# A change to a kernel

A Trainium2 kernel in Tile. Each change is traced through the code before it is run; then its result is given, and at the end why.

## The inputs

From the reference program:

~~~python
kernel_name = 'mk_hybrid_d1_jaxref_r8_52dbc0'
~~~

The reference program's inputs, by name, type and shape:

~~~text
L0_attn_a_x: float32 [4, 1024, 128]
L0_attn_a_Wq: float32 [128, 128]
L0_attn_a_Wk: float32 [128, 128]
L0_attn_a_Wv: float32 [128, 128]
L0_attn_a_Wo: float32 [128, 128]
L0_attn_b_ln_g: float32 [128]
L0_attn_b_ln_b: float32 [128]
L0_attn_b_W_in: float32 [128, 512]
L0_attn_b_conv_w: float32 [256, 4]
L0_attn_b_conv_b: float32 [256]
L0_attn_b_W_xp: float32 [256, 40]
L0_attn_b_W_dt: float32 [8, 256]
L0_attn_b_b_dt: float32 [256]
L0_attn_b_A_log: float32 [256, 16]
L0_attn_b_D_param: float32 [256]
L0_attn_b_W_out: float32 [256, 128]
L0_attn_b_res_scale: float32 [1]
L0_ffn_k0: bool [256, 512]
L0_ffn_k1: bool [512, 512]
L0_ffn_k2: bool [512, 128]
L0_ffn_s0: float32 []
L0_ffn_s1: float32 []
L0_ffn_s2: float32 []
~~~

## The kernel

This version passes the check below. Parts that the changes do not touch are left out, as marked.

~~~python
from contextlib import ExitStack, contextmanager
from itertools import chain
import concourse.bass as bass
import concourse.tile as tile
from concourse import bass_utils, mybir
from concourse._compat import with_exitstack
F32 = mybir.dt.float32
BF16 = mybir.dt.bfloat16
I32 = mybir.dt.int32
U8 = mybir.dt.uint8
F32R = mybir.dt.float32r
AF = mybir.ActivationFunctionType
ALU = mybir.AluOpType
AX = mybir.AxisListType
PSUM = bass.MemoryType.PSUM
P = 128
B, T, C = 4, 1024, 128
NP = B // 2
R = 64
NT = T // R
H, HD = 16, 8
W = 32
# ... lines 23 to 25 left out
FF = 512
E, N, DC, DR = 256, 16, 4, 8
NH = E // P
CH = 512
@with_exitstack
def hybrid_kernel(ctx: ExitStack, tc: tile.TileContext, x, Wq, Wk, Wv, Wo, ln_g, ln_b, W_in, conv_w,
# ... lines 32 to 34 left out
    class InOrder:
        def __init__(self, engine):
            self.engine = engine
# ... lines 38 to 42 left out
    ve, te, sc, gp = (InOrder(e) for e in (nc.vector, nc.tensor, nc.scalar, nc.gpsimd))
    const = ctx.enter_context(tc.tile_pool(name="const", bufs=1))
    xpool = ctx.enter_context(tc.tile_pool(name="xpool", bufs=1))
    small = ctx.enter_context(tc.tile_pool(name="small", bufs=4))
    dram = ctx.enter_context(tc.tile_pool(name="dram", bufs=1, space=bass.MemoryType.DRAM))
    pools = []
    def bank(name):
        return pools[-1].tile([P, CH], F32, tag="ps", name=name)
    @contextmanager
    def banks(n):
        with tc.tile_pool(name=f"psum{len(pools)}", bufs=n, space=PSUM) as pool:
            pools.append(pool)
            yield
            pools.pop()
    xs = []
    for bp in range(NP):
# ... lines 59 to 61 left out
        for bp in range(NP):
# ... lines 63 to 69 left out
    ident = const.tile([P, P], F32, name="ident")
# ... lines 71 to 73 left out
    spread = const.tile([P, N, P], BF16, name="spread")
    def tables():
        with tc.tile_pool(name="setup", bufs=1) as setup:
# ... lines 77 to 104 left out
    def ln_stats(src, name):
        st = small.tile([P, 4, 6], F32, tag="st", name=f"st_{name}")
        mv = small.tile([P, 4, 2], F32, tag="mv", name=f"mv_{name}")
        for i in range(4):
            ve.bn_stats(st[:, i, :], src[:, i, :])
            ve.bn_aggr(mv[:, i, :], st[:, i, :])
        rs = small.tile([P, 4], F32, tag="rs", name=f"rs_{name}")
        gp.tensor_scalar_add(rs, mv[:, :, 1:2].rearrange("p m o -> p (m o)"), EPS)
        gp.tensor_tensor(rs, rs, minus_half, ALU.pow)
        return mv, rs
    def ln_apply(dst, src, stats, name):
        mv, rs = stats
        nm = small.tile([P, 4], F32, tag="nm", name=f"nm_{name}")
        ve.scalar_tensor_tensor(nm, mv[:, :, 0:1].rearrange("p m o -> p (m o)"), -1.0, rs, ALU.mult, ALU.mult)
        for i in range(4):
            sc.activation(dst[:, i, :], src[:, i, :], AF.Identity, bias=nm[:, i : i + 1], scale=rs[:, i : i + 1])
    def attention(actx):
        wp = actx.enter_context(tc.tile_pool(name="attw", bufs=1))
        ap2 = actx.enter_context(tc.tile_pool(name="att2", bufs=2))
# ... lines 124 to 126 left out
        tiles = [(bp, m) for bp in range(NP) for m in range(NT)]
# ... lines 128 to 144 left out
        def weights_in():
            wt = spare("wt")
            for i in range(4):
                te.transpose(wt[:, i * C : (i + 1) * C], wsrc[i], ident)
            sc.copy(wqkv.rearrange("p i c -> p (i c)"), wt[:, : 3 * C])
            sc.copy(woT, wt[:, 3 * C :])
        rs = wp.tile([P, NP, NT], F32, name="rs_a")
        nm = wp.tile([P, NP, NT], F32, name="nm_a")
        def stats(bp, c):
            ms = slice(4 * c, 4 * c + 4)
            st = small.tile([P, 4, 6], F32, tag="sta", name=f"sta{bp}_{c}", bufs=2)
            mv = small.tile([P, 4, 2], F32, tag="mva", name=f"mva{bp}_{c}", bufs=2)
            for i in range(4):
                ve.bn_stats(st[:, i, :], xs[bp][:, 4 * c + i, :])
                ve.bn_aggr(mv[:, i, :], st[:, i, :])
            sd = small.tile([P, 4], F32, tag="sda", name=f"sda{bp}_{c}", bufs=2)
            sc.activation(sd, mv[:, :, 1:2].rearrange("p m o -> p (m o)"), AF.Sqrt, bias=eps_t)
            ve.reciprocal(rs[:, bp, ms], sd)
            ve.scalar_tensor_tensor(
                nm[:, bp, ms], mv[:, :, 0:1].rearrange("p m o -> p (m o)"), -1.0, rs[:, bp, ms], ALU.mult, ALU.mult
            )
        kv = [ap2.tile([P, NT, 2 * C], F32, name=f"kv{bp}", tag="kv") for bp in range(NP)]
        vS = [ap2.tile([P, C, NT], F32, name=f"vS{bp}", tag="vS") for bp in range(NP)]
        prep = {}
        def prep_steps(cc):
            bp, c = divmod(cc, NT // 4)
            xn = ap2.tile([P, 4, C], F32, name=f"xn{cc}", tag="xn")
            for i in range(4):
                m = 4 * c + i
                sc.activation(
                    xn[:, i, :], xs[bp][:, m, :], AF.Identity, bias=nm[:, bp, m : m + 1], scale=rs[:, bp, m : m + 1]
                )
            tp = spare(f"tp{cc}")
            for i in range(4):
                te.transpose(tp[:, i * P : (i + 1) * P], xn[:, i, :], ident)
            yield
            xnT = ap2.tile([P, CH], F32, name=f"xnT{cc}", tag="xnT")
            sc.copy(xnT, tp)
            pq, pk = spare(f"pq{cc}"), spare(f"pk{cc}")
            te.matmul(pq, wqkv[:, 0, :], xnT, start=True, stop=True)
            te.matmul(pk, wqkv[:, 1, :], xnT, start=True, stop=True)
            def project(i):
                pn = spare(f"pn{cc}_{i}")
                te.matmul(
                    pn[:, : 3 * C], xnT[:, i * P : (i + 1) * P], wqkv.rearrange("p i c -> p (i c)"),
# ... lines 190 to 192 left out
            qs = ap2.tile([P, 4, C], F32, name=f"qs{cc}", tag="qs")
            def keep_rows(i, pn):
                m = 4 * c + i
                sc.copy(qs[:, i], pn[:, :C])
                sc.copy(kv[bp][:, m], pn[:, C : 3 * C])
                sc.copy(vS[bp][:, :, m], pn[:, 2 * C : 3 * C])
            yield
            qT = ap3.tile([P, CH], F32, name=f"qT{cc}", tag="qT")
            sc.copy(qT, pq)
            kT = ap2.tile([P, CH], F32, name=f"kT{cc}", tag="kT")
            sc.copy(kT, pk)
            kx = kxs[cc % 2]
            for h in range(H):
                rows = slice(h * HD, (h + 1) * HD)
                nc.sync.dma_start(kx[rows, :, h % HB, :], kT[rows, :].rearrange("p (t x) -> p t x", t=4))
            for i0 in (0, 2):
                pn = project(i0), project(i0 + 1)
                yield
                keep_rows(i0, pn[0])
                keep_rows(i0 + 1, pn[1])
            vd = dram.tile([4, P, C], F32, name=f"vd{cc}")
            nc.sync.dma_start(vd.rearrange("t p c -> p t c"), kv[bp][:, 4 * c : 4 * c + 4, C:])
            vr = ap2.tile([P, 16, C], F32, name=f"vr{cc}", tag="vr")
# ... lines 216 to 220 left out
        S, E, rdens, win, prods, prodv, ew, psum, outs = ({} for _ in range(9))
        def scores(i):
            bp, m = tiles[i]
            qT, kx, _, _ = prep[i // 4]
# ... lines 225 to 227 left out
            for g in range(4):
                rows = slice(g * W, (g + 1) * W)
                for hf in range(2):
                    ch = slice(hf * 64, hf * 64 + 64)
                    heads = slice(hf * HB, (hf + 1) * HB)
                    q = qT[ch, q0 + g * W : q0 + (g + 1) * W]
                    te.matmul(
                        ps[rows, heads, 0, :], q, kx[ch, i % 4, :, g * W : (g + 1) * W], start=True, stop=True
                    )
                    if g % 2:
                        before = kx[ch, i % 4, :, (g - 1) * W : g * W]
                    elif m:
                        before = before_tile[ch, :, (g + 1) * W : (g + 2) * W]
                    else:
                        continue
                    te.matmul(ps[rows, heads, 1, :], q, before, start=True, stop=True)
            S[i] = ap2.tile([P, H, W + NT], F32, name=f"S{i}", tag="S")
            sc.copy(S[i][:, :, :W], ps[:, :, 0, :])
        def product(i):
            bp, m = tiles[i]
            if m:
                prods[i] = ap3.tile([P, NT - 1, C], F32, name=f"prod{i}", tag="prod")
                gp.tensor_tensor(
                    prods[i][:, :m], kv[bp][:, :m, :C],
                    prep[i // 4][2][:, i % 4 : i % 4 + 1, :].to_broadcast([P, m, C]), ALU.mult,
                )
        def softmax_scores(i):
            bp, m = tiles[i]
            n = W + m
            ps, s = psum.pop(("s", i)), S[i]
            if m:
                ve.copy_predicated(
                    s[:, :, :W], prev_mask.unsqueeze(1).to_broadcast([P, H, W]), ps[:, :, 1, :]
                )
                ve.tensor_reduce(
                    s[:, :, W:n].rearrange("p h m -> p m h"),
                    prods.pop(i)[:, :m].rearrange("p m (h d) -> p m h d", h=H), AX.X, ALU.add,
                )
            else:
                for g in range(4):
                    rows = slice(g * W, (g + 1) * W)
                    data = ps[rows, :, 1, :] if g % 2 else neg[rows].unsqueeze(2).to_broadcast([W, H, W])
                    ve.copy_predicated(
                        s[rows, :, :W], prev_mask[rows].unsqueeze(1).to_broadcast([W, H, W]), data
# ... lines 272 to 274 left out
            ve.tensor_tensor(s[:, :, :n], s[:, :, :n], mx.unsqueeze(2).to_broadcast([P, H, n]), ALU.subtract)
        def softmax_exp(i):
            n = W + tiles[i][1]
            E[i] = ap2.tile([P, H, W + NT], F32, name=f"E{i}", tag="E")
            sc.activation(E[i][:, :, :n], S.pop(i)[:, :, :n], AF.Exp, scale=SCALE)
        def softmax_sum(i):
            bp, m = tiles[i]
            n = W + m
            den = small.tile([P, H], F32, name=f"den{i}", tag="den")
            ve.tensor_reduce(den, E[i][:, :, :n], AX.X, ALU.add)
            rdens[i] = small.tile([P, H], F32, name=f"rden{i}", tag="rden")
            ve.reciprocal(rdens[i], den)
        def normalise(i):
            bp, m = tiles[i]
            n = W + m
            rden = rdens.pop(i)
            win[i] = ap2.tile([P, H, W], F32, name=f"ew{i}", tag="ew")
            gp.tensor_tensor(win[i], E[i][:, :, :W], rden.unsqueeze(2).to_broadcast([P, H, W]), ALU.mult)
            if m:
                er = E[i][:, :, W:n]
                gp.tensor_tensor(er, er, rden.unsqueeze(2).to_broadcast([P, H, m]), ALU.mult)
                prodv[i] = ap3.tile([P, C, NT - 1], F32, name=f"prodv{i}", tag="prod")
                gp.tensor_tensor(
                    prodv[i][:, :, :m].rearrange("p (h d) m -> p h d m", h=H),
                    vS[bp][:, :, :m].rearrange("p (h d) m -> p h d m", h=H),
                    er.unsqueeze(2).to_broadcast([P, H, HD, m]), ALU.mult,
                )
            del E[i]
        def weights(i):
            pt = spare(f"pt{i}")
            e = win.pop(i).rearrange("p h k -> p (h k)")
            for j in range(4):
                te.transpose(pt[:, j * P : (j + 1) * P], e[:, j * P : (j + 1) * P], ident)
            pt3 = pt.rearrange("p (a q) -> p a q", q=W)
            eo = ap2.tile([P, 16, W], F32, name=f"eo{i}", tag="eo")
            ve.tensor_tensor(eo, pt3, own_t.unsqueeze(1).to_broadcast([P, 16, W]), ALU.mult)
            ep = ap2.tile([P, 16, W], F32, name=f"ep{i}", tag="ep")
            if long(i):
                ve.tensor_tensor(ep, pt3, prev_t.unsqueeze(1).to_broadcast([P, 16, W]), ALU.mult)
            else:
                sc.copy(ep.rearrange("p a q -> p (a q)"), pt)
            ew[i] = eo, ep
        def long(i):
            return tiles[i][1] >= NT // 2
        def weights_before(i):
            if not long(i):
                eo, ep = ew[i]
                gp.tensor_sub(ep, ep, eo)
        def strided(i):
            bp, m = tiles[i]
            if m:
                outs[i] = ap2.tile([P, C], F32, name=f"or{i}", tag="or")
                ve.tensor_reduce(outs[i], prodv.pop(i)[:, :, :m], AX.X, ALU.add)
        def spread_values(i):
            vr = prep[i // 4][3]
            for a in range(4):
                rows = slice(a * W, (a + 1) * W)
                src = vr[rows, i % 4 * 4 : i % 4 * 4 + 4].rearrange("k g (j a d) -> k (g j) a d", j=4, d=HD)
                dst = vbs[i % 4][rows].rearrange("k g (j a d) -> k (g j) a d", j=4, d=HD)
                sc.copy(dst[:, :, a], src[:, :, a])
        def values(i):
            bp, m = tiles[i]
            eo, ep = (t.rearrange("p (j g) q -> p j g q", g=4) for t in ew.pop(i))
            vb, before = vbs[i % 4], vbs[(i - 1) % 4]
            pa = spare(f"pa{i}").rearrange("p (g j q) -> p g j q", g=4, j=4)
            for g in range(4):
                te.matmul(pa[:, g], vb[:, g], eo[:, :, g], start=g == 0, stop=False, skip_group_check=True)
            for g in range(4):
                if g % 2 or m:
                    te.matmul(
                        pa[:, g], vb[:, g - 1] if g % 2 else before[:, g + 1], ep[:, :, g],
# ... lines 346 to 348 left out
            for j in range(4):
                rows = slice(j * W, (j + 1) * W)
                sc.copy(oT[rows].rearrange("c (g q) -> c g q", g=4), pa[rows, :, j])
            orT = None
            if m:
                pot = spare(f"pot{i}")
                te.transpose(pot[:, :P], outs.pop(i), ident)
                orT = ap2.tile([P, P], F32, name=f"orT{i}", tag="orT")
                sc.copy(orT, pot[:, :P])
            outs[i] = oT, orT
        def project_out(i):
            bp, m = tiles[i]
            oT, orT = outs.pop(i)
            py = outs[i] = spare(f"py{i}")[:, :C]
            te.matmul(py, oT, woT, start=True, stop=orT is None)
            if orT is not None:
                te.matmul(py, orT, woT, start=False, stop=True)
        def residual(i):
            bp, m = tiles[i]
            ve.tensor_add(xs[bp][:, m, :], xs[bp][:, m, :], outs.pop(i))
        LEAD = 6
        preps = {}
        last = len(tiles)
        for i in range(-LEAD, last + 4):
            def at(k, stage):
                if 0 <= i + k < last:
                    stage(i + k)
            cc, step = divmod(i + LEAD, 4)
            if i < 0 and i + LEAD < NT // 4:
                for bp in range(NP):
                    stats(bp, i + LEAD)
# ... lines 380 to 386 left out
            at(-4, residual)
            at(-3, values)
            at(0, softmax_scores)
            at(1, scores)
            if step == 0 and cc < last // 4:
                preps[cc] = prep_steps(cc)
            for k in list(preps):
                next(preps[k], None)
            at(-2, spread_values)
            at(0, softmax_exp)
            at(-2, strided)
            at(-2, weights_before)
    with ExitStack() as actx:
        keep.append(True)
# ... lines 401 to 422 stand in the diff
                if w.may():
                    w.run()
    fw = ctx.enter_context(tc.tile_pool(name="ffnw", bufs=1))
    fx = ctx.enter_context(tc.tile_pool(name="ffnx", bufs=2))
    with tc.tile_pool(name="kload", bufs=1) as kl:
        k0s = kl.tile([P, 2, FF], U8, name="k0s")
        nc.gpsimd.dma_start(k0s, k0.rearrange("(i p) f -> p i f", p=P))
        k1s = kl.tile([P, 4, FF], U8, name="k1s")
        nc.gpsimd.dma_start(k1s, k1.rearrange("(i p) f -> p i f", p=P))
        k2s = kl.tile([P, 4, C], U8, name="k2s")
        nc.gpsimd.dma_start(k2s, k2.rearrange("(i p) f -> p i f", p=P))
        scal = fw.tile([P, 4], F32, name="scal")
        for i, s in enumerate((s0, s1, s2, res_scale)):
            nc.gpsimd.dma_start(scal[:, i : i + 1], s.partition_broadcast(P))
# ... lines 437 to 440 left out
        ve.tensor_sub(sign, sign, below)
        total = fw.tile([P, 1], F32, name="total")
        ve.tensor_mul(below, scal[:, 0:2], sign)
        ve.tensor_scalar_mul(below, below, 2.0)
        ve.tensor_mul(total, below[:, 0:1], below[:, 1:2])
        ve.tensor_mul(total, total, scal[:, 2:3])
        twice = fw.tile([P, 2], F32, name="twice")
        ve.tensor_scalar_mul(twice, sign, 2.0)
        w0 = fw.tile([P, FF], F32R, name="w0")
        diff = kl.tile([P, FF], F32, name="diff")
        ve.tensor_sub(diff, k0s[:, 0], k0s[:, 1])
        ve.tensor_scalar_mul(w0, diff, twice[:, 0:1])
        w1 = fw.tile([P, 4, FF], F32R, name="w1")
# ... lines 454 to 538 stand in the diff
        return t
    g_t, b_t = vec("ln_g", ln_g, 1), vec("ln_b", ln_b, 1)
    cb_t, bdt_t, dp_t = vec("cb", conv_b, NH), vec("bdt", b_dt, NH), vec("dp", D_param, NH)
    w_in = mw.tile([P, 2 * E], F32, name="w_in")
    nc.sync.dma_start(w_in, W_in)
    cw = mw.tile([P, NH, DC], F32, name="cw")
    nc.gpsimd.dma_start(cw, conv_w.rearrange("(h p) k -> p h k", p=P))
    w_xp = mw.tile([P, NH, 6 * N + DR], F32, name="w_xp")
    xp = W_xp.rearrange("(h p) r -> p h r", p=P)
    for i in range(3):
        nc.gpsimd.dma_start(w_xp[:, :, 2 * N * i : 2 * N * (i + 1)], xp[:, :, DR:])
    nc.gpsimd.dma_start(w_xp[:, :, 6 * N :], xp[:, :, :DR])
    w_dt = mw.tile([6 * N + DR, E], F32, name="w_dt")
    nc.gpsimd.dma_start(w_dt[6 * N :, :], W_dt)
    a_t = mw.tile([P, NH, N], F32, name="a_t")
    nc.gpsimd.dma_start(a_t, A_log.rearrange("(h p) n -> p h n", p=P))
    sc.activation(a_t, a_t, AF.Exp)
    ve.tensor_scalar_mul(a_t, a_t, -1.0)
    w_out = mw.tile([P, NH, C], F32, name="w_out")
    nc.sync.dma_start(w_out, W_out.rearrange("(h p) c -> p h c", p=P))
    conv_d = mw.tile([P, NH, DC, P], F32, name="conv_d")
    skip_d = mw.tile([P, NH, P], F32, name="skip_d")
    for h in range(NH):
# ... lines 562 to 821 stand in the diff
        "L0_attn_b_W_out", "L0_attn_b_res_scale", "L0_ffn_k0", "L0_ffn_k1", "L0_ffn_k2",
        "L0_ffn_s0", "L0_ffn_s1", "L0_ffn_s2"]
def kernel(**inputs):
    import numpy as np
    import concourse.bacc as bacc
    nc = bacc.Bacc("TRN2", target_bir_lowering=False, num_devices=1)
    arrays, args = {}, []
    for name in _INS:
        a = np.ascontiguousarray(inputs[name])
        if a.ndim == 0:
            a = a.reshape(1)
        arrays[f"in_{name}_dram"] = a
        args.append(nc.dram_tensor(f"in_{name}_dram", a.shape, mybir.dt.from_np(a.dtype), kind="ExternalInput").ap())
    args.append(nc.dram_tensor("out_0_dram", (B, T, C), F32, kind="ExternalOutput").ap())
# ... lines 836 to 839 left out
~~~

## The check

Each version is built for the chip and then run in the instruction-level simulator with its race detector on. The run must end, and the outputs must be finite and agree with the reference within bounds. A version can fail by a data race, a semaphore race, a deadlock, NaN or inf, wrong values, a read of memory that it has not written, or a refusal by the build. The simulator fills memory that was never written with NaN and refuses most reads of bytes that still belong to an earlier tile. Tile gives a tile its slot at its first write; tiles of one tag take their slots in the order in which the code first writes them, while other ready work may be reordered; a deadlock over slots is found when the kernel is built.

## Change 1, to the kernel above

~~~diff
--- before.py
+++ after.py
@@ -401,22 +401,19 @@
         attention(actx)
         keep.clear()
     class Piece:
-        def __init__(self, banks=0, evict=False, same=False, ready=None):
-            self.banks, self.evict, self.same, self.ready = banks, evict, same, ready
-    FILL, FILL2, EVICT, NEXT, SAME = Piece(1), Piece(2), Piece(evict=True), Piece(), Piece(same=True)
+        def __init__(self, banks=0, us=0.0, evict=False, same=False, ready=None):
+            self.banks, self.us, self.evict, self.same, self.ready = banks, us, evict, same, ready
+    EVICT, NEXT, SAME = Piece(evict=True), Piece(), Piece(same=True)
+    def fill(us, banks=1):
+        return Piece(banks, us)
     class Work:
-        def __init__(self, pieces, length, first, last):
-            self.pieces, self.length, self.first, self.last = pieces, length, first, last
-            self.done, self.turn = 0, None
+        def __init__(self, pieces):
+            self.pieces = pieces
             self.next = next(pieces, None)
         def run(self):
-            if not self.next.evict:
-                self.done += 1
             self.next = next(self.pieces, None)
         def may(self):
             return self.next is not None and (self.next.ready is None or self.next.ready())
-        def due(self, i):
-            return self.done < self.length * (i + 1 - self.first) / (self.last + 1 - self.first)
     def weave(*works):
         while any(w.next for w in works):
             for w in works:
@@ -454,85 +451,81 @@
         ve.tensor_scalar(w1, k1s, twice[:, 1:2], sign[:, 1:2], ALU.mult, ALU.subtract)
         w2 = fw.tile([P, 4, C], F32R, name="w2")
         ve.tensor_scalar(w2, k2s, 2.0, -1.0, ALU.mult, ALU.add)
-    fed = {}
-    MLP_PIECES = (NT // 4) * 10
-    NORM_PIECES = (NT // 4) * 5
-    PRE_PIECES = 2 * 14
-    OUT_PIECES = NT // 4
-    def mlp(bp, tag, store, hp=None):
+    fed = set()
+    CT = NT // 4
+    HALF = CT // 2
+    def mlp(bp, c, tag, split, pool, store=False):
         xt = xs[bp]
-        parts = 1 if hp is None else 2
-        kind = F32 if hp is None else F32R
+        parts = 2 if split else 1
+        kind = F32R if split else F32
         def wt(w):
-            return w.bitcast(F32) if hp is None else w
+            return w if split else w.bitcast(F32)
         def evict(dst, src, relu):
             if relu:
                 sc.activation(dst[:, 0], src, AF.Relu)
             else:
                 sc.copy(dst[:, 0], src)
-            if hp is not None:
+            if split:
                 high = dst[:, 0].bitcast(F32)
                 if relu:
                     ve.scalar_tensor_tensor(dst[:, 1], src, 0.0, high, ALU.max, ALU.subtract)
                 else:
                     ve.tensor_sub(dst[:, 1], src, high)
-        for c in range(NT // 4):
-            u = f"{tag}{bp}_{c}"
-            tiles = xt[:, 4 * c : 4 * c + 4, :]
-            yield NEXT
-            stats = ln_stats(tiles, f"f{u}")
-            yield NEXT
-            xn = fx.tile([P, 4, C], F32, name=f"fxn{u}", tag="fxn")
-            ln_apply(xn, tiles, stats, f"f{u}")
-            yield FILL
-            tp = bank(f"ftp{u}")
+        u = f"{tag}{bp}_{c}"
+        tiles = xt[:, 4 * c : 4 * c + 4, :]
+        stats = ln_stats(tiles, f"f{u}")
+        yield NEXT
+        xn = fx.tile([P, 4, C], F32, name=f"fxn{u}", tag="fxn")
+        ln_apply(xn, tiles, stats, f"f{u}")
+        yield fill(1.2)
+        tp = bank(f"ftp{u}")
+        for i in range(4):
+            te.transpose(tp[:, i * P : (i + 1) * P], xn[:, i, :], ident)
+        yield EVICT
+        xnT = pool.tile([P, 2, CH], kind, name=f"fxnT{u}", tag="fxnT")
+        evict(xnT, tp, False)
+        h1 = pool.tile([P, 4, 2, CH], kind, name=f"h1{u}", tag="h1")
+        h2 = pool.tile([P, 4, CH], F32, name=f"h2{u}", tag="h2")
+        for f0 in (0, 2):
+            yield fill(1.0 if split else 1.8, 2)
+            pf = [bank(f"pf{u}_{f0 + f}") for f in range(2)]
+            for f in range(2):
+                w = wt(w0[:, (f0 + f) * P : (f0 + f + 1) * P])
+                for s in range(parts):
+                    te.matmul(pf[f], w, xnT[:, s], start=s == 0, stop=s == parts - 1)
+            yield EVICT
+            for f in range(2):
+                evict(h1[:, f0 + f], pf[f], True)
+        for f in range(4):
+            yield fill(2.0 if split else 3.5)
+            pg = bank(f"pg{u}_{f}")
             for i in range(4):
-                te.transpose(tp[:, i * P : (i + 1) * P], xn[:, i, :], ident)
+                w = wt(w1[:, i, f * P : (f + 1) * P])
+                for s in range(parts):
+                    te.matmul(pg, w, h1[:, i, s], start=i + s == 0, stop=i == 3 and s == parts - 1)
             yield EVICT
-            xnT = (hp or f2).tile([P, parts, CH], kind, name=f"fxnT{u}", tag="fxnT")
-            evict(xnT, tp, False)
-            h1 = (hp or f1).tile([P, 4, parts, CH], kind, name=f"h1{u}", tag="h1")
-            h2 = (hp or f1).tile([P, 4, parts, CH], kind, name=f"h2{u}", tag="h2")
-            for f0 in (0, 2):
-                yield FILL2
-                pf = [bank(f"pf{u}_{f0 + f}") for f in range(2)]
-                for f in range(2):
-                    w = wt(w0[:, (f0 + f) * P : (f0 + f + 1) * P])
-                    for s in range(parts):
-                        te.matmul(pf[f], w, xnT[:, s], start=s == 0, stop=s == parts - 1)
-                yield EVICT
-                for f in range(2):
-                    evict(h1[:, f0 + f], pf[f], True)
+            sc.activation(h2[:, f], pg, AF.Relu)
+        yield fill(3.9)
+        po = bank(f"pfo{u}")
+        for i in range(4):
             for f in range(4):
-                yield FILL
-                pg = bank(f"pg{u}_{f}")
-                for i in range(4):
-                    w = wt(w1[:, i, f * P : (f + 1) * P])
-                    for s in range(parts):
-                        te.matmul(pg, w, h1[:, i, s], start=i + s == 0, stop=i == 3 and s == parts - 1)
-                yield EVICT
-                evict(h2[:, f], pg, True)
-            yield FILL
-            po = bank(f"pfo{u}")
-            for i in range(4):
-                for f in range(4):
-                    for s in range(parts):
-                        te.matmul(
-                            po[:, i * C : (i + 1) * C], h2[:, f, s, i * P : (i + 1) * P], wt(w2[:, f]),
-                            start=f + s == 0, stop=f == 3 and s == parts - 1,
-                        )
-            yield EVICT
-            xc = tiles.rearrange("p m c -> p (m c)")
-            ve.scalar_tensor_tensor(xc, po, total, xc, ALU.mult, ALU.add)
-            if store:
-                for b2 in range(2):
-                    nc.sync.dma_start(
-                        out[2 * bp + b2].rearrange("(m r) c -> r m c", r=R)[:, 4 * c : 4 * c + 4, :],
-                        xt[b2 * R : (b2 + 1) * R, 4 * c : 4 * c + 4, :],
-                    )
-            fed[tag, bp] = c + 1
+                te.matmul(
+                    po[:, i * C : (i + 1) * C], h2[:, f, i * P : (i + 1) * P], w2[:, f].bitcast(F32),
+                    start=f == 0, stop=f == 3,
+                )
+        yield EVICT
+        xc = tiles.rearrange("p m c -> p (m c)")
+        ve.scalar_tensor_tensor(xc, po, total, xc, ALU.mult, ALU.add)
+        if store:
+            for b2 in range(2):
+                nc.sync.dma_start(
+                    out[2 * bp + b2].rearrange("(m r) c -> r m c", r=R)[:, 4 * c : 4 * c + 4, :],
+                    xt[b2 * R : (b2 + 1) * R, 4 * c : 4 * c + 4, :],
+                )
+        fed.add((tag, bp, c))
     mw = ctx.enter_context(tc.tile_pool(name="mamw", bufs=1))
-    mn = ctx.enter_context(tc.tile_pool(name="mamn", bufs=1))
+    mn = ctx.enter_context(tc.tile_pool(name="mamn", bufs=2))
+    f1 = ctx.enter_context(tc.tile_pool(name="ffn1", bufs=1))
     def vec(name, src, n):
         t = mw.tile([P, n], F32, name=name)
         nc.gpsimd.dma_start(t, src.rearrange("(h p) -> p h", p=P))
@@ -562,260 +555,299 @@
         for k in range(DC):
             gp.tensor_scalar_mul(conv_d[:, h, k], ident, cw[:, h, k : k + 1])
         gp.tensor_scalar_mul(skip_d[:, h], ident, dp_t[:, h : h + 1])
-    def mamba_norm(bp):
-        xnT = mn.tile([P, 2, T], F32, name=f"mxnT{bp}", tag="mxnT")
-        mamba_in[bp] = xnT
-        for c in range(NT // 4):
-            u = f"{bp}_{c}"
-            tiles = xs[bp][:, 4 * c : 4 * c + 4, :]
-            yield Piece(ready=lambda c=c: fed.get(("a", bp), 0) > c)
-            stats = ln_stats(tiles, f"z{u}")
+    tails = [mw.tile([P, NH, DC - 1], F32, name=f"tail{b2}") for b2 in range(2)]
+    carry = [mw.tile([P, NH, N], F32, name=f"carry{b2}") for b2 in range(2)]
+    parts_in_order = [(b, f) for bp in range(NP) for f in range(2) for b in (2 * bp, 2 * bp + 1)]
+    order_of = {k: i for i, k in enumerate(parts_in_order)}
+    PAIRS = N // 2
+    units = [(b, f, h, j) for b, f in parts_in_order for h in range(NH) for j in range(PAIRS)]
+    PER = NH * PAIRS
+    mamba_in, mamba_pre, prepared = {}, {}, set()
+    now = [0]
+    def mamba_norm(bp, c):
+        u = f"{bp}_{c}"
+        f = c // HALF
+        tiles = xs[bp][:, 4 * c : 4 * c + 4, :]
+        before = order_of[2 * bp, f] - 4
+        yield Piece(
+            ready=lambda: ("a", bp, c) in fed and (before < 0 or parts_in_order[before + 1] in prepared)
+        )
+        stats = ln_stats(tiles, f"z{u}")
+        yield NEXT
+        z = fx.tile([P, 4, C], F32, name=f"z{u}", tag="z")
+        ln_apply(z, tiles, stats, f"z{u}")
+        gp.tensor_add(tiles, tiles, z)
+        yield NEXT
+        stats = ln_stats(z, f"n{u}")
+        yield NEXT
+        xn = fx.tile([P, 4, C], F32, name=f"mxn{u}", tag="fxn")
+        ln_apply(xn, z, stats, f"n{u}")
+        if c % HALF == 0:
+            mamba_in[bp, f] = mn.tile([P, 2, CH], F32, name=f"mxnT{bp}_{f}", tag="mxnT")
+        yield fill(1.2)
+        tp = bank(f"mtp{u}")
+        for i in range(4):
+            te.transpose(tp[:, i * P : (i + 1) * P], xn[:, i, :], ident)
+        yield EVICT
+        t0 = c % HALF * 4 * R
+        ve.tensor_scalar(
+            mamba_in[bp, f][:, :, t0 : t0 + 4 * R].rearrange("p b (m r) -> p m b r", r=R),
+            tp.rearrange("p (m b r) -> p m b r", b=2, r=R), g_t, b_t, ALU.mult, ALU.add,
+        )
+        fed.add(("n", bp, c))
+    def mamba_pre_half(b, f):
+        bp, b2, k = b // 2, b % 2, order_of[b, f]
+        yield Piece(
+            ready=lambda: all(("n", bp, c) in fed for c in range(f * HALF, (f + 1) * HALF))
+            and (k < 2 or now[0] >= (k - 1) * PER + 3)
+            and (k < 3 or ("o", *parts_in_order[k - 3]) in fed),
+            same=True,
+        )
+        v = f"{b}_{f}"
+        xnT = mamba_in[bp, f][:, b2, :]
+        u = m1.tile([P, NH, CH + DC - 1], F32, name=f"u{v}", tag="zu")
+        gate = m2.tile([P, NH, CH], F32, name=f"gate{v}", tag="gate", bufs=3)
+        u2 = m2.tile([P, NH, CH], F32, name=f"u2{v}", tag="u2")
+        dt = m2.tile([P, NH, CH], F32, name=f"dt{v}", tag="dt")
+        du = m2.tile([P, NH, CH], F32, name=f"du{v}", tag="du")
+        bc = m2.tile([6 * N, CH], BF16, name=f"bc{v}", tag="bc")
+        bd = dram.tile([N, CH], F32, name=f"bd{v}")
+        dtl = m1.tile([6 * N + DR, CH], F32, name=f"dtl{v}", tag="dtl")
+        mamba_pre[b, f] = gate, u2, dt, du, bc, bd
+        if f:
+            gp.tensor_copy(u[:, :, : DC - 1], tails[b2])
+        else:
+            gp.memset(u[:, :, : DC - 1], 0.0)
+        yield fill(1.8, 2)
+        pu = [bank(f"pu{v}_{h}") for h in range(NH)]
+        for h in range(NH):
+            te.matmul(pu[h], w_in[:, h * P : (h + 1) * P], xnT, start=True, stop=True)
+        yield EVICT
+        for h in range(NH):
+            sc.copy(u[:, h, DC - 1 :], pu[h])
+        if f == 0:
+            gp.tensor_copy(tails[b2], u[:, :, CH:])
+        yield fill(1.8, 2)
+        pz = [bank(f"pz{v}_{h}") for h in range(NH)]
+        for h in range(NH):
+            te.matmul(pz[h], w_in[:, E + h * P : E + (h + 1) * P], xnT, start=True, stop=True)
+        yield EVICT
+        for h in range(NH):
+            sc.activation(gate[:, h], pz[h], AF.Silu)
+        for h in range(NH):
+            yield fill(3.5)
+            pc = bank(f"pc{v}_{h}")
+            for k in range(DC):
+                te.matmul(pc, conv_d[:, h, k], u[:, h, k : k + CH], start=k == 0, stop=k == DC - 1)
+            yield EVICT
+            sc.activation(u2[:, h], pc, AF.Silu, bias=cb_t[:, h : h + 1])
+        yield fill(1.8)
+        px = bank(f"px{v}")
+        for h in range(NH):
+            te.matmul(px[: 6 * N + DR], w_xp[:, h], u2[:, h], start=h == 0, stop=h == NH - 1)
+        yield EVICT
+        sc.copy(bc, px[: 6 * N])
+        sc.copy(dtl[6 * N :], px[6 * N : 6 * N + DR])
+        sc.copy(dtl[:N], px[:N])
+        nc.sync.dma_start(bd, dtl[:N])
+        res = m1.tile([P, CH], F32, name=f"res{v}", tag="res")
+        ve.tensor_sub(res[: 4 * N], px[: 4 * N], bc[: 4 * N])
+        yield SAME
+        ve.tensor_copy(bc[: 4 * N], res[: 4 * N])
+        ve.tensor_sub(res[: 2 * N], res[: 2 * N], bc[: 2 * N])
+        ve.tensor_copy(bc[: 2 * N], res[: 2 * N])
+        yield fill(1.8, 2)
+        pd = [bank(f"pd{v}_{h}") for h in range(NH)]
+        for h in range(NH):
+            te.matmul(pd[h], w_dt[6 * N :, h * P : (h + 1) * P], dtl[6 * N :], start=True, stop=True)
+        yield EVICT
+        e = m1.tile([P, NH, CH], F32, name=f"e{v}", tag="e")
+        for h in range(NH):
+            sc.activation(e[:, h], pd[h], AF.Abs, bias=bdt_t[:, h : h + 1])
+            ve.tensor_scalar(dt[:, h], pd[h], bdt_t[:, h : h + 1], 0.0, ALU.add, ALU.max)
+        sc.activation(e, e, AF.Exp, scale=-1.0)
+        yield NEXT
+        w = m1.tile([P, NH, CH], F32, name=f"w{v}", tag="w")
+        ve.tensor_scalar_add(w, e, 1.0)
+        flat = [t.rearrange("p h t -> p (h t)") for t in (e, w)]
+        ve.scalar_tensor_tensor(flat[0], flat[1], 1.0, flat[0], ALU.subtract, ALU.subtract)
+        yield NEXT
+        sc.activation(w, w, AF.Ln)
+        for h in range(NH):
             yield NEXT
-            z = fx.tile([P, 4, C], F32, name=f"z{u}", tag="z")
-            ln_apply(z, tiles, stats, f"z{u}")
-            gp.tensor_add(tiles, tiles, z)
+            gp.tensor_sub(w[:, h], w[:, h], e[:, h])
+            gp.tensor_add(dt[:, h], dt[:, h], w[:, h])
             yield NEXT
-            stats = ln_stats(z, f"n{u}")
-            yield NEXT
-            xn = fx.tile([P, 4, C], F32, name=f"mxn{u}", tag="fxn")
-            ln_apply(xn, z, stats, f"n{u}")
-            yield FILL
-            tp = bank(f"mtp{u}")
+            gp.tensor_mul(du[:, h], dt[:, h], u2[:, h])
+        prepared.add((b, f))
+    def mamba_out(b, f):
+        yield Piece(ready=lambda: ("g", b, f) in fed, same=True)
+        xt, gate = xs[b // 2], mamba_pre[b, f][0]
+        rows = slice((b % 2) * R, (b % 2 + 1) * R)
+        for q in range(HALF):
+            yield fill(2.2)
+            po = bank(f"pmo{b}_{f}{q}")
             for i in range(4):
-                te.transpose(tp[:, i * P : (i + 1) * P], xn[:, i, :], ident)
-            yield EVICT
-            ve.tensor_scalar(
-                xnT[:, :, c * 4 * R : (c + 1) * 4 * R].rearrange("p b (m r) -> p m b r", r=R),
-                tp.rearrange("p (m b r) -> p m b r", b=2, r=R), g_t, b_t, ALU.mult, ALU.add,
-            )
-            fed["n", bp] = c + 1
-    chunks = [slice(c * CH, (c + 1) * CH) for c in range(T // CH)]
-    mamba_in, mamba_pre, prepared = {}, {}, set()
-    def mamba_pre_batch(b):
-        yield Piece(ready=lambda: fed.get(("n", b // 2), 0) >= NT // 8, same=True)
-        xnT = mamba_in[b // 2][:, b % 2, :]
-        u = m1.tile([P, NH, T + DC - 1], F32, name=f"u{b}", tag="zu")
-        gate = m2.tile([P, NH, T], F32, name=f"gate{b}", tag="gate")
-        u2 = [m2.tile([P, T], F32, name=f"u2{b}_{h}", tag="u2", bufs=3) for h in range(NH)]
-        dt = m2.tile([P, NH, T], F32, name=f"dt{b}", tag="dt")
-        du = m2.tile([P, NH, T], F32, name=f"du{b}", tag="du")
-        bc = m2.tile([6 * N, T], BF16, name=f"bc{b}", tag="bc")
-        bd = dram.tile([N, T], F32, name=f"bd{b}")
-        dtl = m1.tile([6 * N + DR, T], F32, name=f"dtl{b}", tag="dtl")
-        mamba_pre[b] = gate, u2, dt, du, bc, bd
-        gp.memset(u[:, :, : DC - 1], 0.0)
-        for c, cols in enumerate(chunks):
-            yield Piece(2, ready=lambda c=c: fed.get(("n", b // 2), 0) >= (c + 1) * NT // 8)
-            pu = [bank(f"pu{b}_{h}{c}") for h in range(NH)]
-            for h in range(NH):
-                te.matmul(pu[h], w_in[:, h * P : (h + 1) * P], xnT[:, cols], start=True, stop=True)
-            yield EVICT
-            for h in range(NH):
-                sc.copy(u[:, h, DC - 1 + c * CH : DC - 1 + (c + 1) * CH], pu[h])
-            yield FILL2
-            pz = [bank(f"pz{b}_{h}{c}") for h in range(NH)]
-            for h in range(NH):
-                te.matmul(pz[h], w_in[:, E + h * P : E + (h + 1) * P], xnT[:, cols], start=True, stop=True)
-            yield EVICT
-            for h in range(NH):
-                sc.activation(gate[:, h, cols], pz[h], AF.Silu)
-            for h in range(NH):
-                yield FILL
-                pc = bank(f"pc{b}_{h}{c}")
-                for k in range(DC):
-                    te.matmul(
-                        pc, conv_d[:, h, k], u[:, h, k + c * CH : k + (c + 1) * CH], start=k == 0, stop=k == DC - 1
-                    )
-                yield EVICT
-                sc.activation(u2[h][:, cols], pc, AF.Silu, bias=cb_t[:, h : h + 1])
-            yield FILL
-            px = bank(f"px{b}_{c}")
-            for h in range(NH):
-                te.matmul(px[: 6 * N + DR], w_xp[:, h], u2[h][:, cols], start=h == 0, stop=h == NH - 1)
-            yield EVICT
-            sc.copy(bc[:, cols], px[: 6 * N])
-            sc.copy(dtl[6 * N :, cols], px[6 * N : 6 * N + DR])
-            sc.copy(dtl[:N, cols], px[:N])
-            nc.sync.dma_start(bd[:, cols], dtl[:N, cols])
-            res = m1.tile([P, CH], F32, name=f"res{b}_{c}", tag="res")
-            ve.tensor_sub(res[: 4 * N], px[: 4 * N], bc[: 4 * N, cols])
-            yield SAME
-            ve.tensor_copy(bc[: 4 * N, cols], res[: 4 * N])
-            ve.tensor_sub(res[: 2 * N], res[: 2 * N], bc[: 2 * N, cols])
-            ve.tensor_copy(bc[: 2 * N, cols], res[: 2 * N])
-            yield FILL2
-            pd = [bank(f"pd{b}_{h}{c}") for h in range(NH)]
-            for h in range(NH):
-                te.matmul(
-                    pd[h], w_dt[6 * N :, h * P : (h + 1) * P], dtl[6 * N :, cols], start=True, stop=True
-                )
-            yield EVICT
-            e = m1.tile([P, NH, CH], F32, name=f"e{b}_{c}", tag="e")
-            for h in range(NH):
-                sc.activation(e[:, h], pd[h], AF.Abs, bias=bdt_t[:, h : h + 1])
-                ve.tensor_scalar(dt[:, h, cols], pd[h], bdt_t[:, h : h + 1], 0.0, ALU.add, ALU.max)
-            sc.activation(e, e, AF.Exp, scale=-1.0)
-            yield NEXT
-            w = m1.tile([P, NH, CH], F32, name=f"w{b}_{c}", tag="w")
-            ve.tensor_scalar_add(w, e, 1.0)
-            flat = [t.rearrange("p h t -> p (h t)") for t in (e, w)]
-            ve.scalar_tensor_tensor(flat[0], flat[1], 1.0, flat[0], ALU.subtract, ALU.subtract)
-            yield NEXT
-            sc.activation(w, w, AF.Ln)
-            for h in range(NH):
-                yield NEXT
-                gp.tensor_sub(w[:, h], w[:, h], e[:, h])
-                gp.tensor_add(dt[:, h, cols], dt[:, h, cols], w[:, h])
-                yield NEXT
-                gp.tensor_mul(du[:, h, cols], dt[:, h, cols], u2[h][:, cols])
-        prepared.add(b)
-    def mamba_out(b):
-        xt, gate = xs[b // 2], mamba_pre[b][0]
-        rows = slice((b % 2) * R, (b % 2 + 1) * R)
-        for q in range(NT // 4):
-            yield FILL
-            po = bank(f"pmo{b}_{q}")
-            for i in range(4):
-                m = 4 * q + i
+                t0 = (4 * q + i) * R
                 for h in range(NH):
                     te.matmul(
-                        po[rows, i * C : (i + 1) * C], gate[:, h, m * R : (m + 1) * R], w_out[:, h],
+                        po[rows, i * C : (i + 1) * C], gate[:, h, t0 : t0 + R], w_out[:, h],
                         start=h == 0, stop=h == NH - 1,
                     )
             yield EVICT
-            xc = xt[rows, 4 * q : 4 * q + 4, :].rearrange("p m c -> p (m c)")
+            c = f * HALF + q
+            xc = xt[rows, 4 * c : 4 * c + 4, :].rearrange("p m c -> p (m c)")
             ve.scalar_tensor_tensor(xc, po[rows, :], scal[rows, 3:4], xc, ALU.mult, ALU.add)
-            fed["o", b] = q + 1
-    states = [(b, h, n) for b in range(B) for h in range(NH) for n in range(N)]
-    PER = NH * N
+        fed.add(("o", b, f))
     def scans(wide, other, ready):
         bss, dbs, das, hss, pcs = {}, {}, {}, {}, {}
         py = {}
+        last = len(units) - 1
         def load_b(i):
-            if i < len(states):
-                b, _, n = states[i]
-                ready(b)
-                bss[i] = m2.tile([P, T], F32, name=f"bs{i}", tag="bs", bufs=3)
-                nc.sync.dma_start(bss[i], mamba_pre[b][5][n, :].partition_broadcast(P))
+            if i <= last:
+                b, f, _, j = units[i]
+                ready(b, f)
+                bss[i] = m2.tile([P, 2, CH], F32, name=f"bs{i}", tag="bs", bufs=3)
+                nc.sync.dma_start(bss[i], mamba_pre[b, f][5][2 * j : 2 * j + 2, :].partition_broadcast(P))
         def drive(i):
-            if i < len(states):
-                b, h, n = states[i]
-                dbs[i] = m2.tile([P, T], F32, name=f"db{i}", tag="db", bufs=3)
-                gp.tensor_tensor(dbs[i], mamba_pre[b][3][:, h], bss.pop(i), ALU.mult)
-        def decay(i):
-            if i < len(states):
-                b, h, n = states[i]
-                das[i] = wide.tile([P, T], F32, name=f"da{i}", tag="da")
-                sc.activation(das[i], mamba_pre[b][2][:, h], AF.Exp, scale=a_t[:, h, n : n + 1])
-        def pair(i):
-            if 0 <= i < len(states):
-                gp.tensor_add(hss[i + 1], hss[i + 1], hss.pop(i))
+            if i <= last:
+                b, f, h, _ = units[i]
+                dbs[i] = m2.tile([P, 2, CH], F32, name=f"db{i}", tag="db", bufs=3)
+                gp.tensor_tensor(
+                    dbs[i], mamba_pre[b, f][3][:, h].unsqueeze(1).to_broadcast([P, 2, CH]), bss.pop(i), ALU.mult
+                )
+        def decay(i, k):
+            if i <= last:
+                b, f, h, j = units[i]
+                n = 2 * j + k
+                das[i, k] = wide.tile([P, CH], F32, name=f"da{i}_{k}", tag="da", bufs=2)
+                sc.activation(das[i, k], mamba_pre[b, f][2][:, h], AF.Exp, scale=a_t[:, h, n : n + 1])
+        def fold(i):
+            if 0 <= i <= last:
+                gp.tensor_add(hss[i][:, 0], hss[i][:, 0], hss[i][:, 1])
         def total(i):
-            if i < 0:
+            if not 0 <= i <= last:
                 return
-            b, h, n = states[i]
-            if n == 1:
-                py[b, h] = wide.tile([P, T], F32, name=f"pys{b}_{h}", tag="pys")
-                for cols in chunks:
-                    te.matmul(py[b, h][:, cols], skip_d[:, h], mamba_pre[b][1][h][:, cols], start=True, stop=False)
-            hs = hss.pop(i)
-            for cols in chunks:
-                te.matmul(py[b, h][:, cols], ident, hs[:, cols], start=False, stop=n == N - 1)
+            b, f, h, j = units[i]
+            if j == 0:
+                py[b, f, h] = wide.tile([P, CH], F32, name=f"pys{b}_{f}{h}", tag="pys")
+                te.matmul(py[b, f, h], skip_d[:, h], mamba_pre[b, f][1][:, h], start=True, stop=False)
+            te.matmul(py[b, f, h], ident, hss.pop(i)[:, 0], start=False, stop=j == PAIRS - 1)
         def gated(i):
-            if i >= 0 and states[i][2] == N - 1:
-                b, h, _ = states[i]
-                gate = mamba_pre[b][0]
-                ve.tensor_mul(gate[:, h], gate[:, h], py.pop((b, h)))
+            if not 0 <= i <= last:
+                return
+            b, f, h, j = units[i]
+            if j == PAIRS - 1:
+                gate = mamba_pre[b, f][0]
+                ve.tensor_mul(gate[:, h], gate[:, h], py.pop((b, f, h)))
+                if h == NH - 1:
+                    fed.add(("g", b, f))
         for i in range(3):
             load_b(i)
         for i in range(2):
             drive(i)
-        decay(0)
-        for i, (b, h, n) in enumerate(states):
+        for k in range(2):
+            decay(0, k)
+        for i, (b, f, h, j) in enumerate(units):
+            now[0] = i
             load_b(i + 3)
             drive(i + 2)
-            if n % 2 == 0:
-                pair(i - 2)
-            hss[i] = m2.tile([P, T], F32, name=f"hs{i}", tag="hs", bufs=4)
-            ve.tensor_tensor_scan(hss[i], das.pop(i), dbs.pop(i), 0.0, ALU.mult, ALU.add)
-            pc = wide.tile([P, T], F32, name=f"pcc{i}", tag="pcc")
-            for cols in chunks:
-                te.matmul(pc[:, cols], spread[: 6 * N, n, :], mamba_pre[b][4][:, cols], start=True, stop=True)
-            if n % 2:
-                total(i - 2)
-            other(i, False)
-            decay(i + 1)
-            ve.tensor_tensor(hss[i], hss[i], pc, ALU.mult)
-            gated(i - 2)
-            other(i, True)
-        pair(len(states) - 2)
-        total(len(states) - 1)
-        gated(len(states) - 1)
+            fold(i - 1)
+            hs = hss[i] = m2.tile([P, 2, CH], F32, name=f"hs{i}", tag="hs", bufs=4)
+            db = dbs.pop(i)
+            for k in range(2):
+                n = 2 * j + k
+                first = carry[b % 2][:, h, n : n + 1] if f else 0.0
+                ve.tensor_tensor_scan(hs[:, k], das.pop((i, k)), db[:, k], first, ALU.mult, ALU.add)
+            if f == 0:
+                ve.tensor_copy(carry[b % 2][:, h, 2 * j : 2 * j + 2].unsqueeze(2), hs[:, :, CH - 1 :])
+            pc = wide.tile([P, 2, CH], F32, name=f"pcc{i}", tag="pcc")
+            for k in range(2):
+                te.matmul(
+                    pc[:, k], spread[: 6 * N, 2 * j + k, :], mamba_pre[b, f][4], start=True, stop=True
+                )
+            evictions()
+            for k in range(2):
+                decay(i + 1, k)
+            pieces(0.5)
+            ve.tensor_tensor(hs, hs, pc, ALU.mult)
+            total(i - 2)
+            gated(i - 3)
+            evictions()
+            pieces(0.5)
+        fold(last)
+        for i in (last - 1, last):
+            total(i)
+            gated(i - 1)
+        gated(last)
+    SPARE = 3
+    RATE = 3.0
     works = []
+    owed = [0.0]
     def evictions():
         for w in works:
             while w.next is not None and w.next.evict:
                 w.run()
-    def pieces(i, paced=True):
-        banks_left = 2
+    def pieces(share, forced=False):
+        owed[0] = min(owed[0] + share * RATE, RATE)
+        left = SPARE
         for w in works:
             moved = False
-            while w.may() and not w.next.evict and w.next.banks <= banks_left and not (paced and not w.due(i)):
-                if moved and not w.next.same:
+            while w.may() and not w.next.evict and w.next.banks <= left:
+                if (moved and not w.next.same) or (w.next.us and owed[0] <= 0 and not forced):
                     break
-                banks_left -= w.next.banks
+                left -= w.next.banks
+                owed[0] -= w.next.us
                 w.run()
                 moved = True
-        works[:] = [w for w in works if w.next is not None]
-    def ready(b):
-        while b not in prepared:
+    def ready(b, f):
+        while (b, f) not in prepared:
             evictions()
-            pieces(0, paced=False)
-    def other(i, late):
-        if not late:
-            evictions()
-            return
-        b, h, n = states[i]
-        if h == 0 and n == 1 and b:
-            works.insert(0, Work(mamba_out(b - 1), OUT_PIECES, i, i + 3))
-            if b == 2:
-                works.extend([
-                    Work(mamba_pre_batch(3), PRE_PIECES, i, 3 * PER - 6),
-                    Work(late_mlp(), MLP_PIECES, i + 4, 4 * PER - 2),
-                ])
-        pieces(i)
-    def late_mlp():
-        yield Piece(ready=lambda: fed.get(("o", 1), 0) == NT // 4, same=True)
-        yield from mlp(0, "b", True)
-    with banks(8), tc.tile_pool(name="half", bufs=2) as hp:
-        first = Work(mlp(0, "a", False, hp), 0, 0, 0)
-        norm = Work(mamba_norm(0), 0, 0, 0)
-        weave(first, norm)
-    work = ExitStack()
-    m1 = work.enter_context(tc.tile_pool(name="mam1", bufs=1))
-    m2 = work.enter_context(tc.tile_pool(name="mam2", bufs=2))
-    f1 = work.enter_context(tc.tile_pool(name="ffn1", bufs=1))
-    f2 = work.enter_context(tc.tile_pool(name="ffn2", bufs=2))
+            pieces(0.0, forced=True)
+    def stream(*kinds):
+        for k in kinds:
+            yield from k
+    def late(bp, c, split):
+        f = c // HALF
+        yield Piece(ready=lambda: all(("o", b, f) in fed for b in (2 * bp, 2 * bp + 1)), same=True)
+        yield from mlp(bp, c, "b", split, f1, bp == 1)
+    def late_mlp_store(bp, c, split):
+        yield from late(bp, c, split)
+    m1 = ctx.enter_context(tc.tile_pool(name="mam1", bufs=1))
+    m2 = ctx.enter_context(tc.tile_pool(name="mam2", bufs=2))
+    first_half = range(HALF)
+    second_half = range(HALF, CT)
     with banks(8):
-        weave(Work(mamba_pre_batch(0), 0, 0, 0))
-    with banks(2), tc.tile_pool(name="wide", bufs=1, space=PSUM) as wide:
+        weave(
+            Work(stream(*(mlp(0, c, "a", True, f1) for c in first_half))),
+            Work(stream(*(mamba_norm(0, c) for c in first_half))),
+            Work(mamba_pre_half(*parts_in_order[0])),
+        )
+    with banks(SPARE), tc.tile_pool(name="wide", bufs=1, space=PSUM) as wide:
         keep.append(True)
         works.extend([
-            Work(mamba_pre_batch(1), PRE_PIECES, 0, PER - 6),
-            Work(mlp(1, "a", False), MLP_PIECES, 0, PER + 8),
-            Work(mamba_norm(1), NORM_PIECES, -1, 0),
-            Work(mamba_pre_batch(2), PRE_PIECES, PER - 2, 2 * PER - 5),
+            Work(stream(*(mamba_pre_half(*k) for k in parts_in_order[1:]))),
+            Work(stream(*(mamba_norm(0, c) for c in second_half), *(mamba_norm(1, c) for c in range(CT)))),
+            Work(stream(*(mamba_out(*k) for k in parts_in_order[:-1]))),
+            Work(stream(
+                *(mlp(0, c, "a", True, f1) for c in second_half),
+                *(mlp(1, c, "a", False, f1) for c in first_half),
+                *(late(0, c, False) for c in first_half),
+                *(mlp(1, c, "a", False, f1) for c in second_half),
+                *(late(0, c, False) for c in second_half),
+                *(late(1, c, True) for c in first_half),
+            )),
         ])
-        scans(wide, other, ready)
-        while works:
+        scans(wide, None, ready)
+        while any(w.next for w in works):
             evictions()
-            pieces(0, paced=False)
+            pieces(0.0, forced=True)
         keep.clear()
     with banks(8):
-        weave(Work(mamba_out(B - 1), 0, 0, 0))
-    work.close()
-    with banks(8), tc.tile_pool(name="half", bufs=2) as hp:
-        weave(Work(mlp(1, "b", True, hp), 0, 0, 0))
+        weave(
+            Work(mamba_out(*parts_in_order[-1])),
+            *(Work(late(1, c, True)) for c in second_half),
+        )
 _INS = ["L0_attn_a_x", "L0_attn_a_Wq", "L0_attn_a_Wk", "L0_attn_a_Wv", "L0_attn_a_Wo",
         "L0_attn_b_ln_g", "L0_attn_b_ln_b", "L0_attn_b_W_in", "L0_attn_b_conv_w", "L0_attn_b_conv_b",
         "L0_attn_b_W_xp", "L0_attn_b_W_dt", "L0_attn_b_b_dt", "L0_attn_b_A_log", "L0_attn_b_D_param",
~~~

### Trace

1. Hunks in order.
 - Piece/Work: `us` is added; `length`, `first`, `last` and `due` go.
 - mlp: handles one chunk c. Tags "fxnT", "h1" and "h2" come from the passed `pool`, and h2 loses its split half.
 - Pools: `mn` gets bufs=2, and `f1` opens with bufs=1.
 - Mamba: works per half (CH=512) with new tiles `tails` and `carry`; "gate" has bufs=3, and u2/dt/du/bc have two each.
 - scans: takes states in pairs. PSUM "da" is 2×1 bank, "pys" 1 and "pcc" 2.
 - Driver: SPARE=3 banks, new works lists and a new last weave.

2. PSUM count. wide = 2 + 1 + 2 = 5 banks, and `banks(SPARE)` = 3, so 8 of 8. Each pc[:, k] is 512 fp32, one bank. It fits.

3. SBUF, main growth, per partition.
 - m2: gate 12 KiB, u2/dt/du 24, bc 2, bs 12, db 12, hs 16, so 78 KiB.
 - m1: about 16 KiB. f1: 4 + 16 + 8 = 28. mn: 8. fx: 8. fw: about 12. mw: about 11. xs: 16. const: over 4.
 - The visible sum is under 190 KiB, against about 208 usable by the Trainium skill's SBUF page. The gap exceeds 5 KiB, so no byte sum is needed.

4. Can the Python loop in `ready` spin for ever? PER = 2·8 = 16, CT = 4, HALF = 2. Part k is demanded at i = 16k−3.
 - Its gate `now[0] >= (k - 1) * PER + 3` holds there, since 16k−3 ≥ 16k−13.
 - "o" of part k−3 needs "g", set at loop 16(k−3)+15+3 = 16k−30, earlier.
 - Part 4 needs norm(1,0) and norm(1,1). These need "a" of (1,0) and (1,1), which follow only mlp(0,2) and mlp(0,3) in the stream, and (1,0) prepared.
 - Part 6 needs "a" of (1,2) and (1,3), queued behind late(0,0) and late(0,1). Those need "o" of parts 0 and 1, set long before i=93. The loop ends.

5. Slots of the half buffers.
 - pre(k) writes the u2/dt/du/bc slots of k−2 once now ≥ 16(k−1)+3. The last reader of bc is the pc matmul of loop 16(k−1)−1, already traced; drive and decay run ahead of it.
 - Gate has three slots, with "o" of k−3 required first.
 - mxnT: half (1,0) reuses the slot of (0,0) only after `parts_in_order[before + 1] in prepared`, which is (1,0), the second reader.
 - All these reads precede the new write.

6. Scan, trips 0, 8 and 127.
 - i=0: bs0–2 and db0–1 exist. load_b(3) reuses bs0, read by drive(0). drive(2) fills db's third slot.
 - hs(i) reuses hs(i−4), last read by total(i−4) in loop i−2.
 - i=127: total(125) and gated(124); then the tail does fold(127), total(126), gated(125), total(127), gated(126), gated(127). Nothing is lost.

7. Does "pys", one slot, lock? For a unit u with j==0, loop u+2 runs total(u) (new pys) before gated(u−1) (last read of the old one). The first matmul must wait for a VectorE multiply written later. That multiply needs total(u−1) from loop u+1 and the VectorE work before it, which needs pc matmuls issued earlier. None of these needs the new pys, so no cycle forms.

8. Carried state. `carry[b % 2]` is copied from hs[:, :, CH-1:] before `ve.tensor_tensor(hs, hs, pc, ALU.mult)`, both on VectorE and ordered by Tile's dependencies. The order (0,0),(1,0),(0,1),(1,1),(2,0) has carry[0] written, read, then rewritten. tails follows the same sequence: u has CH+3 columns, and `u[:, :, CH:]` gives the last three. Each has a writer before its f=1 reader.

9. f1 has one slot per tag. Who interleaves on it? In the first weave and in the scan phase all mlp and late pieces sit in one `stream`, one after another. There the previous chunk's readers are all traced before the next xnT write.

10. The last weave differs: `*(Work(late(1, c, True)) for c in second_half)` makes two separate Works, A (c=2) and B (c=3). Both wait on the same ("o",2,1) and ("o",3,1). The weave runs one piece of each Work per round, in list order. When mamba_out(3,1) adds its mark, A and then B pass in that round, and they stay in lockstep.

11. Rounds from there: ln_stats A, B; xn A, B (two "fxn" slots, enough); tp A, tp B. Then the EVICT round: A writes xnT_A and B writes xnT_B, both tag "fxnT", one slot. A still has to read xnT_A in both `for f0 in (0, 2)` trips. So xnT_B's first write waits for A's f0=2 matmuls, traced three rounds later (pf 0/1, evict, pf 2/3).

12. Could reordering rescue it? `keep.clear()` precedes this weave; what InOrder does with `keep` is in left-out lines, so TensorE order may be free here. The banks settle it without that. All `bank()` tiles share tag "ps", and Tile first writes tiles of one tag in code order: pfA0, pfA1, pfB0, pfB1, pfA2, pfA3.
 - pfB0's first write is `te.matmul(pf[f], w, xnT[:, s], ...)` on xnT_B, so it waits for the slot of xnT_A.
 - That slot is freed only after pfA2 and pfA3 are written from xnT_A.
 - pfA2 may not be first written before pfB0 and pfB1.
 The cycle closes: xnT_B → release of xnT_A → pfA2 → pfB0 → xnT_B. Eight banks do not help, because the order is what binds.

13. Would a TensorE that keeps code order change this? It adds the same edge, B's pf 0/1 ahead of A's pf 2/3. "h1" has one slot too: h1_B's first write waits for A's pg matmuls, which lie behind B's pf tiles in "ps". That is a second cycle of the same kind.

14. Remaining operands: h2 in F32 with `w2[:, f].bitcast(F32)` matches dtypes on both sides. The scan's [P,1] initial is an SBUF pointer scalar on the same partitions as its inputs. gp touches only SBUF tiles. No refusal appears in these.

15. Weighing: space, bank count, half-buffer rotation and carried state close. The lockstep pair on one-slot f1 tags yields a cycle on every schedule that respects tag order, and a slot deadlock is found when the kernel is built, ahead of any simulated value. The forecast is a deadlock in the last weave.

Verdict before the run: it deadlocks (chance of passing: 4 in 100).

### Result

The version deadlocked.

~~~text
DeadlockException: Deadlock detected!
Tile fxnTb1_3_7978 (needed by I-7979, InstTensorCopy from kernel.py::40) is waiting for a slot of tag 'fxnT' of pool 'ffn1' (bufs=1); all of that tag's slots are held by fxnTb1_2_7973.
If the tiles on a line above must be live at the same time, raise bufs= for their tag or give some of them another tag.
  line 868, in kernel: with tile.TileContext(nc) as tc:
~~~

## Trying a fix

Steps 10 to 12 found this: `fxnTb1_3` is chunk 3's `xnT`, `fxnTb1_2` chunk 2's, on the single slot of 'ffn1'. The two Works need one `stream`. Another slip goes too: `late` passes `bp == 1` as `store`, so pair 0 never reaches `out`.

~~~diff
--- before.py
+++ after.py
@@ -811,5 +811,5 @@
         f = c // HALF
         yield Piece(ready=lambda: all(("o", b, f) in fed for b in (2 * bp, 2 * bp + 1)), same=True)
-        yield from mlp(bp, c, "b", split, f1, bp == 1)
+        yield from mlp(bp, c, "b", split, f1, True)
     def late_mlp_store(bp, c, split):
         yield from late(bp, c, split)
@@ -847,5 +847,5 @@
         weave(
             Work(mamba_out(*parts_in_order[-1])),
-            *(Work(late(1, c, True)) for c in second_half),
+            Work(stream(*(late(1, c, True) for c in second_half))),
         )
 _INS = ["L0_attn_a_x", "L0_attn_a_Wq", "L0_attn_a_Wk", "L0_attn_a_Wv", "L0_attn_a_Wo",
~~~

One stream traces every read of chunk 2's `xnT`, `h1` and `h2` before chunk 3's writes, as in the scan phase, and adds no space; a second slot per tag would cost 28 KiB. Storing both pairs fills all of `out`, four chunks each, after the final residual add. What remains is a race or a wrong value that the build failure hid, most likely in the carried scan or the paced pieces. Chance of passing: 82 in 100.

The patched version passed the check.

The run confirms that one `stream` removes the slot deadlock and that no further fault shows in the simulator; it settles nothing about the chip. The cause's "The two Works need one `stream`" is too strong: a second slot of each of the three tags would break the cycle too. Whether it fits is another matter: the figures of step 3 add up to about 181 KiB, and 28 more make about 209, against about 208 usable. The patch needs no space, and gives up the last two chunks' interleaving. "`out`" without pair 0 rests on printed lines; its effect was not run alone.

## Why change 1 failed

Tiles of one tag are first written in code order, as the check states, so two interleaved chunks on a one-slot tag lock when the holder's last reader stands, in another tag, behind a tile that needs the waiter. The message prints only the `fxnT` edge; the `ps` edge follows from the printed lines and that rule.

Before the change, the last weave ran one `Work` over `mlp(1, "b", True, hp)`. Its loop traced one chunk to its end before the next, and `hp` had `bufs=2`.

Second rule: each pair's final chunks must be stored. Before the change both `"b"` calls passed `True`; the change passed `bp == 1`. In the printed lines nothing else stores pair 0.

On a chip. The build stops while the instructions are being ordered, so no program exists and nothing reaches a chip.

The trace in hindsight. Steps 10 to 12 decided it, and the message confirms their tag, pool, holder and waiter.

Step 13 is false in its link: h1_B is said to close a cycle because A's pg matmuls "lie behind B's pf tiles". B's `pf` matmuls read `xnT`, not `h1`. The `h1` cycle would close through chunk 3's first `pg`, which reads its `h1` and precedes chunk 2's last three `pg` tiles.

A second fault was missed by the trace: the `store` argument of `late`. The patched version passes `True`; the failing version stopped at the build, so the missing store never showed in a run. The `pys` order examined in step 7 is unchanged in the patched version, which passed.

To carry over. When chunks that ran in one stream become separate interleaved works, count the slots of every tag they share, and check whether the holder's last reads sit behind the waiter's tiles in another tag's code order. Check too that every output is still stored.
